# Attention setup reworked: W_o and W_uv split into bf16 pairs for the N product, PSUM banks reassigned, and first scores, exponents and N splits interleaved on PE, ACT and DVE

A Trainium2 kernel in raw Bass, reviewed for correctness before it was run.

## The reference

~~~python
import numpy as np
import jax
import jax.numpy as jnp
def _softmax(x, axis=-1):
    return jax.nn.softmax(x, axis=axis)
def _gelu(x):
    return jax.nn.gelu(x, approximate=True)
def _silu(x):
    return jax.nn.silu(x)
def _sigmoid(x):
    return jax.nn.sigmoid(x)
def _layernorm(x, axis=-1, eps=1e-05):
    m = jnp.mean(x, axis=axis, keepdims=True)
    v = jnp.var(x, axis=axis, keepdims=True)
    return (x - m) / jnp.sqrt(v + eps)
def _scatter_add(tgt, idx, src, axis=0):
    return tgt.at[idx].add(src)
def _segment_sum(src, seg, n):
    return jax.ops.segment_sum(src, seg, n)
kernel_name = 'mk_macaron_d1_jaxref_r8_b28879'
def setup_inputs(seed: int=0):
    np.random.seed(seed)
    _w = jnp.asarray
    def _L0_attn_setup():
        import jax, jax.numpy as jnp
        import numpy as np
        D_MODEL = 256
        D_HEAD = 128
        N_HEADS = 16
        D_LATENT = 64
        B = 2
        S = 256
        key = jax.random.key(seed)
        ks = jax.random.split(key, 6)
        sc = 0.02
        return {'x': jax.random.normal(ks[0], (B, S, D_MODEL), jnp.float32), 'W_down': jax.random.normal(ks[1], (D_LATENT, D_MODEL), jnp.float32) * sc, 'W_uk': jax.random.normal(ks[2], (N_HEADS * D_HEAD, D_LATENT), jnp.float32) * sc, 'W_uv': jax.random.normal(ks[3], (N_HEADS * D_HEAD, D_LATENT), jnp.float32) * sc, 'W_q': jax.random.normal(ks[4], (N_HEADS * D_HEAD, D_MODEL), jnp.float32) * sc, 'W_o': jax.random.normal(ks[5], (D_MODEL, N_HEADS * D_HEAD), jnp.float32) * sc}
    _L0_attn_in = _L0_attn_setup()
    def _L0_ffn_setup():
        import jax, jax.numpy as jnp
        import numpy as np
        import math
        NUM_EXPERTS = 12
        TOP_K = 2
        CAP_FACTOR = 1.25
        key = jax.random.key(seed)
        k0, k1, k2, k3, k4 = jax.random.split(key, 5)
        B, S, H, F = (4, 512, 256, 32)
        hidden_states = jax.random.normal(k0, (B, S, H), jnp.float32)
        gate_w = jax.random.normal(k1, (NUM_EXPERTS, H), jnp.float32) * 0.02
        w1 = jax.random.normal(k2, (NUM_EXPERTS, F, H), jnp.float32) * 0.02
        w2 = jax.random.normal(k3, (NUM_EXPERTS, H, F), jnp.float32) * 0.02
        w3 = jax.random.normal(k4, (NUM_EXPERTS, F, H), jnp.float32) * 0.02
        return dict(hidden_states=hidden_states, gate_w=gate_w, w1=w1, w2=w2, w3=w3)
    _L0_ffn_in = _L0_ffn_setup()
    _d = {'L0_attn_x': _L0_attn_in['x'], 'L0_attn_W_down': _L0_attn_in['W_down'], 'L0_attn_W_uk': _L0_attn_in['W_uk'], 'L0_attn_W_uv': _L0_attn_in['W_uv'], 'L0_attn_W_q': _L0_attn_in['W_q'], 'L0_attn_W_o': _L0_attn_in['W_o'], 'L0_ffn_gate_w': _L0_ffn_in['gate_w'], 'L0_ffn_w1': _L0_ffn_in['w1'], 'L0_ffn_w2': _L0_ffn_in['w2'], 'L0_ffn_w3': _L0_ffn_in['w3']}
    _x0 = _d['L0_attn_x']
    _d['L0_attn_x'] = jax.random.normal(jax.random.fold_in(jax.random.key(seed), 1), (2, 512, 256), dtype=_x0.dtype)
    del _x0
    return _d
def reference(L0_attn_x, L0_attn_W_down, L0_attn_W_uk, L0_attn_W_uv, L0_attn_W_q, L0_attn_W_o, L0_ffn_gate_w, L0_ffn_w1, L0_ffn_w2, L0_ffn_w3):
    def _L0_attn_ref(x, W_down, W_uk, W_uv, W_q, W_o):
        import jax, jax.numpy as jnp
        import numpy as np
        D_MODEL = 256
        D_HEAD = 128
        N_HEADS = 16
        D_LATENT = 64
        B = 2
        S = 256
        b, s, _ = x.shape
        h, dh = (N_HEADS, D_HEAD)
        latents = x @ W_down.T
        keys = latents @ W_uk.T
        values = latents @ W_uv.T
        q = (x @ W_q.T).reshape(b, s, h, dh).transpose(0, 2, 1, 3)
        k = keys.reshape(b, s, h, dh).transpose(0, 2, 1, 3)
        v = values.reshape(b, s, h, dh).transpose(0, 2, 1, 3)
        scores = jnp.einsum('bhqd,bhkd->bhqk', q, k) / jnp.sqrt(jnp.float32(dh))
        causal = jnp.tril(jnp.ones((s, s), dtype=bool))
        scores = jnp.where(causal, scores, -jnp.inf)
        attn = jax.nn.softmax(scores, axis=-1)
        ctx = jnp.einsum('bhqk,bhkd->bhqd', attn, v)
        ctx = ctx.transpose(0, 2, 1, 3).reshape(b, s, h * dh)
        return ctx @ W_o.T
    def _L0_ffn_ref(hidden_states, gate_w, w1, w2, w3):
        import jax, jax.numpy as jnp
        import numpy as np
        import math
        NUM_EXPERTS = 12
        TOP_K = 2
        CAP_FACTOR = 1.25
        B, S, H = hidden_states.shape
        T = B * S
        E = gate_w.shape[0]
        cap = math.ceil(T / E * CAP_FACTOR)
        x = hidden_states.reshape(T, H)
        logits = x @ gate_w.T
        probs = jax.nn.softmax(logits, axis=-1)
        rw, sel = jax.lax.top_k(probs, TOP_K)
        rw = rw / rw.sum(axis=-1, keepdims=True)
        ar_cap = jnp.arange(cap)
        ar_flat = jnp.arange(TOP_K * T, dtype=jnp.int32)
        def per_expert(e, we1, we2, we3):
            mask = sel.T == e
            fm = mask.ravel()
            pos = jnp.cumsum(fm) - 1
            slot_idx = jnp.where(fm & (pos < cap), pos, cap)
            buf = jnp.zeros(cap + 1, jnp.int32).at[slot_idx].set(ar_flat)
            flat = buf[:cap]
            valid = ar_cap < fm.sum()
            tok = flat % T
            slot = flat // T
            xs = x[tok]
            h = jax.nn.silu(xs @ we1.T * (xs @ we3.T)) @ we2.T
            w = jnp.where(valid, rw[tok, slot], 0.0)
            return (tok, h * w[:, None])
        toks, contribs = jax.vmap(per_expert)(jnp.arange(E), w1, w2, w3)
        out = jnp.zeros((T, H), x.dtype).at[toks.ravel()].add(contribs.reshape(-1, H))
        return out.reshape(B, S, H)
    x = L0_attn_x
    x = x + 0.5 * _L0_ffn_ref(_layernorm(x, axis=-1), L0_ffn_gate_w, L0_ffn_w1, L0_ffn_w2, L0_ffn_w3)
    x = x + _L0_attn_ref(_layernorm(x, axis=-1), L0_attn_W_down, L0_attn_W_uk, L0_attn_W_uv, L0_attn_W_q, L0_attn_W_o)
    x = x + 0.5 * _L0_ffn_ref(_layernorm(x, axis=-1), L0_ffn_gate_w, L0_ffn_w1, L0_ffn_w2, L0_ffn_w3)
    return x
_drawn_inputs = setup_inputs
def setup_inputs(seed=0):
    import zlib
    import numpy as np
    out = dict(_drawn_inputs(seed))
    spreads = {}
    factors = {'L0_attn_W_down': 7.206,
     'L0_attn_W_uk': 8.0,
     'L0_attn_W_uv': 6.324,
     'L0_attn_W_q': 8.0,
     'L0_attn_W_o': 6.436,
     'L0_ffn_gate_w': 8.0,
     'L0_ffn_w1': 8.0,
     'L0_ffn_w2': 8.0,
     'L0_ffn_w3': 8.0}
    for name, (base, spread) in spreads.items():
        noise = np.random.default_rng([zlib.crc32(name.encode()), seed]).standard_normal(out[name].shape)
        drawn = base * np.exp(spread * noise) if base else spread * noise
        out[name] = jnp.asarray(drawn.astype(out[name].dtype))
    for name, factor in factors.items():
        out[name] = (out[name] * factor).astype(out[name].dtype)
    return out
~~~

## The kernel before

This version passed the check below.

Parts that the change does not touch are left out, as marked.

~~~python
import concourse.bass as bass
from concourse import mybir
from contextlib import ExitStack
def bass_macaron_moe_mla_moe(
    nc: bass.Bass,
    x_in: bass.AP,
    W_down: bass.AP,
    W_uk: bass.AP,
    W_uv: bass.AP,
    W_q: bass.AP,
    W_o: bass.AP,
    gate_w: bass.AP,
    w1: bass.AP,
    w2: bass.AP,
    w3: bass.AP,
    out: bass.AP,
):
    F32 = mybir.dt.float32
    BF16 = mybir.dt.bfloat16
    FP16 = mybir.dt.float16
    I32 = mybir.dt.int32
    ALU = mybir.AluOpType
    ACT = mybir.ActivationFunctionType
    AX = mybir.AxisListType
    P = 128
    B, SEQ, D = x_in.shape
    T = B * SEQ
    NB = T // P
    SB = SEQ // P
    DC = D // P
    HALF = T // 2
    HB = HALF // P
    E, F, _ = w1.shape
    EF = E * F
    FC = EF // P
    EPC = P // F
    CAP = -(-T * 5 // (E * 4))
    LAT = W_down.shape[0]
    H = W_uk.shape[0] // P
    NP = H // 2
    SCALE = 1.0 / float(P) ** 0.5
    EPS = 1e-5
    HUGE = 1.5e38
    HEAD_UNITS = [[(0, 2, 0), (0, 0, 3 * P)], [(0, 3, 0)], [(0, 1, 0), (1, 1, 2 * P)],
                  [(1, 2, 0), (1, 0, 3 * P)], [(1, 3, 0)]]
    HU = len(HEAD_UNITS)
    UNITS = 2 * HU
    SEQ_DONE = {2: 0, 4: 1}
    SCORE_BANK = [0, 1, 2, 0, 1, 2, 0, 1, 2, 1]
    HELD_BY = [-4, -1, -2, 0, 1, 2, 3, 4, 5, 7]
# ... lines 51 to 53 left out
    with ctx:
        def sb(name, shape, dt):
            return ctx.enter_context(nc.sbuf_tensor(name, shape, dt))
        def sem(name):
            return ctx.enter_context(nc.semaphore(name))
# ... lines 59 to 66 left out
        X = sb("X", [P, NB, D], F32)
# ... lines 68 to 105 left out
        w3T = [sb("w3T_hi", [P, DC, EF], BF16), sb("w3T_lo", [P, DC, EF], BF16)]
        w2T = [sb("w2T_hi", [P, FC, D], BF16), sb("w2T_lo", [P, FC, D], BF16)]
        wdT = [sb("wdT_hi", [P, DC, 2, LAT], BF16), sb("wdT_lo", [P, DC, 2, LAT], BF16)]
        wuk = sb("wuk", [P, H, LAT], F32)
        wuv = sb("wuv", [P, H, LAT], F32)
        wqo = sb("wqo", [P, 2, H * D], F32)
        wq = wqo[:, 0, :].rearrange("p (h d) -> p h d", h=H)
        wo = wqo[:, 1, :].rearrange("p (c n) -> p c n", c=DC)
        uc = wqo[:, :, :].rearrange("p a n -> p (a n)").bitcast(BF16).rearrange("p (h t) -> p h t", h=H)
        woT_buf = sb("woT_buf", [P, H * D], F32)
        woT = woT_buf[:, :].rearrange("p (h d) -> p h d", h=H)
        c_hi = woT_buf[:, :].bitcast(BF16).rearrange("p (n c) -> p n c", n=NB)
        c_lo = ffn_buf[:, :, :].rearrange("p a n -> p (a n)").bitcast(BF16).rearrange("p (n c) -> p n c", n=NB)
        Mq = [sb("Mq_hi", [P, DC, H, LAT], BF16), sb("Mq_lo", [P, DC, H, LAT], BF16)]
        Nv = [sb("Nv_hi", [P, NP, D], BF16), sb("Nv_lo", [P, NP, D], BF16)]
        latT_hi = sb("latT_hi", [P, T], BF16)
        latT_lo = sb("latT_lo", [P, T], BF16)
        lat = sb("lat", [P, NB, 2 * LAT + 1], BF16)
        stage = sb("stage", [P, 2, 2, T], BF16)
        prob = sb("prob", [P, 2, SEQ], F32)
        pT_hi = sb("pT_hi", [P, 2, SEQ], FP16)
# ... lines 127 to 130 left out
        bank = [ctx.enter_context(nc.psum_tensor(f"bank{i}", [P, 512], F32)) for i in range(8)]
        ld = {n: sem(f"ld_{n}") for n in ("x0", "x1", "gate", "w1", "w3", "w2", "wd", "wq", "wuk", "wuv", "wo")}
        consts = sem("consts")
        ones_ready = sem("ones_ready")
# ... lines 135 to 158 left out
        y_ps = [sem(f"y_ps{i}") for i in range(2)]
        x_added = [sem(f"x_added{i}") for i in range(3)]
        w_ps = sem("w_ps")
        w_hi = sem("w_hi")
        w_lo = sem("w_lo")
        m_ps = sem("m_ps")
        m_hi = sem("m_hi")
        m_lo = sem("m_lo")
        woT_ps = sem("woT_ps")
        woT_ready = sem("woT_ready")
        n_ps = sem("n_ps")
        n_hi = sem("n_hi")
        n_lo = sem("n_lo")
        lat_ps = sem("lat_ps")
        lat_hi = sem("lat_hi")
        lat_lo = sem("lat_lo")
        u_ps = sem("u_ps")
        u_hi = sem("u_hi")
        u_lo = sem("u_lo")
# ... lines 178 to 206 left out
        N_W = 2 * DC + 3
        GATE_AT = D + DC * LAT
        def tokens(t):
            return slice(t * HALF, (t + 1) * HALF)
        def blk(n):
            return slice(n * P, (n + 1) * P)
        def beyond(i, j):
            return isinstance(i, int) and i * UNITS + j >= NP * UNITS
        @block.sync
        def _(sp):
            sp.dma_start(X[:, 0:HB // 2, :], x_d[:, 0:HB // 2, :]).then_inc(ld["x0"], 16)
            sp.dma_start(w3n[:, :, :], w3.rearrange("e f d -> (e f) d").rearrange("(j p) d -> p j d", p=P)).then_inc(ld["w3"], 16)
            sp.dma_start(gaten[:, :], gate_w).then_inc(ld["gate"], 16)
            for c in range(DC):
                sp.dma_start(w2n[:, c, :].rearrange("p (e f) -> p e f", e=E),
                             w2[:, blk(c), :].rearrange("e p f -> p e f")).then_inc(ld["w2"], 16)
            sp.dma_start(wdn[:, :], W_down).then_inc(ld["wd"], 16)
            sp.dma_start(wq, W_q.rearrange("(h p) d -> p h d", p=P)).then_inc(ld["wq"], 16)
            sp.dma_start(wuk[:, :, :], W_uk.rearrange("(h p) l -> p h l", p=P)).then_inc(ld["wuk"], 16)
            sp.dma_start(wo, W_o.rearrange("(c p) n -> p c n", p=P)).then_inc(ld["wo"], 16)
            sp.dma_start(wuv[:, :, :], W_uv.rearrange("(h p) l -> p h l", p=P)).then_inc(ld["wuv"], 16)
            sp.wait_ge(woT_ready, 8)
            with sp.Fori(0, NP) as i:
                for t in range(2):
                    sp.wait_ge(u_lo, i * 2 + (t + 1))
                    for side in range(2):
                        for part in range(2):
                            sp.dma_start(uc[LAT * part:LAT * (part + 1), bass.ds(i * 2 + side, 1), tokens(t)],
                                         stage[LAT * side:LAT * (side + 1), 0, part:part + 1, tokens(t)]).then_inc(u_moved[t], 16)
            for n in range(NB):
                sp.wait_ge(x_added[2], n + 1)
                sp.dma_start(out_d[:, n, :], X[:, n, :]).then_inc(stored, 16)
            sp.wait_ge(stored, 16 * NB)
        @block.gpsimd
        def _(pool):
            nc.gpsimd.memset(onesb[:, :], 1.0).then_inc(ones_ready, 1)
            nc.gpsimd.memset(ident[:, :], 0.0)
            nc.gpsimd.memset(tri[:, :], 1.0)
            nc.gpsimd.memset(maskneg[:, :], 0.0)
            nc.gpsimd.memset(sel[:, :, :], 0.0)
            nc.gpsimd.memset(lat[:, :, LAT:LAT + 1], 1.0)
            nc.gpsimd.iota(rank_i[:, :, :], pattern=[[0, NB], [-1, E]], base=E, channel_multiplier=0).then_inc(const_step, 1)
            pool.wait_ge(const_step, 1)
            nc.gpsimd.affine_select(out=ident[:, :], in_=ident[:, :], compare_op=ALU.not_equal, fill=1.0,
                                    base=0, pattern=[[-1, P]], channel_multiplier=1)
# ... lines 252 to 256 left out
            nc.gpsimd.affine_select(out=sel[:, :, :], in_=sel[:, :, :], compare_op=ALU.not_equal, fill=1.0,
                                    base=0, pattern=[[EPC, FC], [1, EPC], [0, F]], channel_multiplier=-1).then_inc(const_step, 1)
            pool.wait_ge(const_step, 2)
            nc.gpsimd.tensor_copy(identb[:, :], ident[:, :])
            nc.gpsimd.affine_select(out=sel[:, :, :], in_=sel[:, :, :], compare_op=ALU.not_equal, fill=1.0,
                                    base=E, pattern=[[EPC, FC], [1, EPC], [0, F]], channel_multiplier=-1).then_inc(consts, 1)
            def ffn(L):
                k = 0
                for t in range(2):
                    for c in range(DC):
                        k += 1
                        pool.wait_ge(xThi_ready[2 * L] if t else xT_32[L], k)
                        nc.gpsimd.tensor_tensor(xT_lo[:, c, tokens(t)], xT[:, c, tokens(t)], xT_hi[:, c, tokens(t)],
                                                ALU.subtract).then_inc(xTlo_ready[2 * L], 1)
                for s in (0, 1, 3):
                    t, j = divmod(s, FC)
                    pool.wait_ge(hThi_ready[L], s + 1)
                    nc.gpsimd.tensor_tensor(hT_lo[:, j, tokens(t)], g[:, j, tokens(t)], hT_hi[:, j, tokens(t)],
                                            ALU.subtract).then_inc(hTlo_pool[L], 1)
            ffn(0)
            pool.wait_ge(n_hi, 4)
            with pool.Fori(0, H - 1) as h:
                for b in range(B):
                    pool.wait_ge(ctx_free, h * B + (B + b + 1))
                    nc.gpsimd.tensor_copy(c_hi[:, SB * b:SB * (b + 1), bass.ts(h, LAT)], cst[:, b, :, :]).then_inc(chi_ready, 1)
                    pool.wait_ge(chi_ready, h * B + (b + 1))
                    nc.gpsimd.tensor_tensor(c_lo[:, SB * b:SB * (b + 1), bass.ts(h, LAT)], cst[:, b, :, :],
                                            c_hi[:, SB * b:SB * (b + 1), bass.ts(h, LAT)], ALU.subtract).then_inc(clo_ready, 1)
            ffn(1)
        @block.scalar
        def _(act):
            act.dma_start(X[:, HB // 2:HB, :], x_d[:, HB // 2:HB, :]).then_inc(ld["x0"], 16)
            act.dma_start(w1n[:, :, :], w1.rearrange("e f d -> (e f) d").rearrange("(j p) d -> p j d", p=P)).then_inc(ld["w1"], 16)
            act.dma_start(X[:, HB:NB, :], x_d[:, HB:NB, :]).then_inc(ld["x1"], 16)
            def layernorm_std(i, t):
                act.wait_ge(var_ready[i], t + 1)
                half = slice(t * HB, (t + 1) * HB)
                nc.scalar.activation(std[:, half], ve[:, half], ACT.Sqrt).then_inc(std_ready[i], 1)
            def split_xT(L, t):
                for c in range(DC):
                    act.wait_ge(xT_32[L] if t else xT_ps[2 * L], DC * t + c + 1)
                    nc.scalar.copy(xT_hi[:, c, tokens(t)], xT[:, c, tokens(t)] if t else bank[6 + c][:, :]).then_inc(xThi_ready[2 * L], 1)
                if t == 0:
                    for c in range(DC):
                        nc.scalar.copy(xT[:, c, tokens(t)], bank[6 + c][:, :]).then_inc(xT_32[L], 1)
            def ffn(L):
                def copy_h1(s):
                    act.wait_ge(h_ps[L], s + 1)
                    if s >= 2:
                        act.wait_ge(z_ready[L], s - 1)
                    nc.scalar.copy(h1c[:, s % 2, :], bank[2 * (s % 2)][:, :]).then_inc(h1_ready[L], 1)
                def silu(s):
                    t, j = divmod(s, FC)
                    act.wait_ge(z_ready[L], s + 1)
                    nc.scalar.activation(g[:, j, tokens(t)], g[:, j, tokens(t)], ACT.Silu).then_inc(silu_ready[L], 1)
                def split_h(s):
                    t, j = divmod(s, FC)
                    act.wait_ge(hw_ready[L], s + 1)
                    nc.scalar.copy(hT_hi[:, j, tokens(t)], g[:, j, tokens(t)]).then_inc(hThi_ready[L], 1)
                copy_h1(0)
                copy_h1(1)
                split_xT(L, 1)
                silu(0)
                silu(1)
                act.wait_ge(dlt_ready[L], 1)
                nc.scalar.activation(e2[:, :], dlt[:, :], ACT.Exp).then_inc(e2_ready[L], 1)
                copy_h1(2)
# ... lines 324 to 333 left out
                for s in range(3, 2 * FC):
                    split_h(s)
            layernorm_std(0, 0)
            for k, (src, dst) in enumerate(weight_splits()):
                act.wait_ge(w_ps, N_W if k >= N_W - 2 else k + 1)
                nc.scalar.copy(dst[0], src).then_inc(w_hi, 1)
                if k == 2 * DC - 1:
                    split_xT(0, 0)
            layernorm_std(0, 1)
            ffn(0)
            for k in range(4):
                act.wait_ge(m_ps, k + 1)
                c, hg = divmod(k, 2)
                nc.scalar.activation(Mq[0][:, c, 8 * hg:8 * hg + 8, :].rearrange("p h l -> p (h l)"), bank[4 + k][:, :],
                                     ACT.Copy, scale=SCALE).then_inc(m_hi, 1)
            layernorm_std(1, 0)
            layernorm_std(1, 1)
            for k in range(8):
                act.wait_ge(woT_ps, k + 1)
                nc.scalar.copy(woT[:, 2 * k:2 * k + 2, :].rearrange("p h d -> p (h d)"), bank[k % 4][:, :]).then_inc(woT_ready, 1)
            for k in range(2 * DC):
                t, c = divmod(k, DC)
                act.wait_ge(xT_ps[1], k + 1)
                nc.scalar.copy(xT_hi[:, c, tokens(t)], bank[k][:, :]).then_inc(xThi_ready[1], 1)
            def split_queries(i, t):
                if not isinstance(i, int):
                    act.wait_ge(u_moved[t], i * 64)
                act.wait_ge(u_ps, i * 2 + (t + 1))
                nc.scalar.copy(stage[:, 0, 0, tokens(t)], bank[7][:, :]).then_inc(u_hi, 1)
            def exponent(i, j):
                u = j % UNITS
                act.wait_ge(max_ready, i * UNITS + (j + 1))
                for n, (b, q, at) in enumerate(HEAD_UNITS[u % HU]):
                    cols = slice(at, at + P * (q + 1))
                    last = nc.scalar.activation(prob[:, u % 2, cols], bank[SCORE_BANK[u]][:, cols], ACT.Exp,
                                                bias=nmax[:, u, n:n + 1])
                last.then_inc(prob_ready, 1)
            def split(i, j):
                act.wait_ge(pT_ps, i * UNITS + (j + 1))
                nc.scalar.copy(pT_hi[:, j % 2, :], bank[3 + j % 2][:, :]).then_inc(pThi_ready, 1)
            def attention_step(i, j, queries=True):
                if not beyond(i, j + 3):
                    exponent(i, j + 3)
                if queries and j in (1, 3):
                    split_queries(i + 1, j // 2)
                if not beyond(i, j + 2):
                    split(i, j + 2)
            split_queries(0, 0)
            for t in range(2):
                act.wait_ge(lat_ps, t + 1)
                nc.scalar.copy(latT_hi[:, tokens(t)], bank[4 + t][:, :]).then_inc(lat_hi, 1)
            act.wait_ge(lat_ps, 3)
            nc.scalar.copy(lat[:, :, 0:LAT], bank[6][:, :].rearrange("p (n l) -> p n l", n=NB)).then_inc(lat_hi, 1)
            split_queries(0, 1)
            for k in range(4):
                act.wait_ge(n_ps, k + 1)
                nc.scalar.copy(Nv[0][:, 2 * k:2 * k + 2, :].rearrange("p h d -> p (h d)"), bank[k][:, :]).then_inc(n_hi, 1)
            exponent(0, 0)
            exponent(0, 1)
            split(0, 0)
            exponent(0, 2)
            split(0, 1)
            attention_step(0, 0)
            with act.Fori(0, NP - 1) as i:
                for j in range(1, UNITS + 1):
                    attention_step(i, j)
            for j in range(1, UNITS):
                attention_step(NP - 1, j, queries=False)
                if j in (UNITS - 2, UNITS - 1):
                    b = j - (UNITS - 2)
                    act.wait_ge(ctx_free, (H - 1) * B + B + b + 1)
                    nc.scalar.copy(c_hi[:, SB * b:SB * (b + 1), (H - 1) * LAT:H * LAT], cst[:, b, :, :]).then_inc(chi_last, 1)
            def context_hi(r, waited):
                act.wait_ge(cT_ps, waited)
                nc.scalar.copy(stage[:, r, 0, :], bank[2 * r][:, :].bitcast(BF16)).then_inc(cThi_ready, 1)
            context_hi(0, 1)
            with act.Fori(0, NB // 2 - 1) as i:
                context_hi(1, i * 2 + 2)
                context_hi(0, i * 2 + 3)
# ... lines 413 to 418 left out
        def _(dve):
# ... lines 420 to 424 left out
            def variances(i, t):
                half = range(HB * t, HB * (t + 1))
                if i == 0:
                    dve.wait_ge(ld[f"x{t}"], 16 * (2 - t))
                for n in half:
                    last = nc.vector.bn_stats(st[:, n, :], X[:, n, :])
# ... lines 431 to 434 left out
                nc.vector.tensor_scalar_add(ve[:, HB * t:HB * (t + 1)], mv[:, HB * t:HB * (t + 1), 1], EPS).then_inc(var_ready[i], 1)
            def normalise_tokens(i, t):
                dve.wait_ge(std_ready[i], t + 1)
                link(nc.vector.reciprocal(rstd[:, HB * t:HB * (t + 1)], std[:, HB * t:HB * (t + 1)]))
                for n in range(HB * t, HB * (t + 1)):
                    nc.vector.tensor_scalar(xn[:, n, :], X[:, n, :], mv[:, n, 0:1], rstd[:, n:n + 1],
                                            ALU.subtract, ALU.mult).then_inc(xn_ready[i], 1)
            def copy_xT(L):
                for c in range(DC):
                    dve.wait_ge(xT_ps[2 * L], DC + c + 1)
                    nc.vector.tensor_copy(xT[:, c, tokens(1)], bank[4 + c][:, :]).then_inc(xT_32[L], 1)
            def split_weights(ks):
                for k, (src, dst) in enumerate(weight_splits()):
                    if k in ks:
                        dve.wait_ge(w_hi, N_W if k >= N_W - 2 else k + 1)
                        nc.vector.tensor_tensor(dst[1], src, dst[0], ALU.subtract).then_inc(w_lo, 1)
            def over_experts(v):
                return v.unsqueeze(2).to_broadcast([P, NB, E])
# ... lines 453 to 458 left out
            def ffn(L):
# ... lines 460 to 470 left out
                def split_h(s):
                    t, j = divmod(s, FC)
                    dve.wait_ge(hThi_ready[L], s + 1)
                    nc.vector.tensor_tensor(hT_lo[:, j, tokens(t)], g[:, j, tokens(t)], hT_hi[:, j, tokens(t)],
                                            ALU.subtract).then_inc(hTlo_dve[L], 1)
                product(0)
                product(1)
# ... lines 478 to 482 left out
                choose(l2[:, :, :], 1)
                nc.vector.tensor_tensor(dlt[:, :], top[:, 1, :], top[:, 0, :], ALU.subtract).then_inc(dlt_ready[L], 1)
                dve.wait_ge(dlt_ready[L], 1)
                dve.wait_ge(e2_ready[L], 1)
# ... lines 487 to 501 left out
                nc.vector.tensor_tensor(wgt_hl[:, :, 1, :], wgt[:, :, :], wgt_hl[:, :, 0, :],
                                        ALU.subtract).then_inc(wgt_ready[L], 1)
                product(2)
                dve.wait_ge(wgtT_ps[L], 1)
# ... lines 506 to 522 left out
            variances(0, 0)
            normalise_tokens(0, 0)
            split_weights(range(2 * DC))
            variances(0, 1)
            split_weights(range(2 * DC, N_W))
            nc.vector.tensor_copy(gateT[:, :, :], bank[5][:, GATE_AT:GATE_AT + DC * E].rearrange("p (c e) -> p c e", c=DC)).then_inc(w_lo, 1)
            normalise_tokens(0, 1)
            copy_xT(0)
            dve.wait_ge(consts, 1)
            ffn(0)
            variances(1, 0)
            variances(1, 1)
            for k in range(4):
                dve.wait_ge(m_hi, k + 1)
                c, hg = divmod(k, 2)
                hi, lo = (m[:, c, 8 * hg:8 * hg + 8, :].rearrange("p h l -> p (h l)") for m in Mq)
                nc.vector.scalar_tensor_tensor(out=lo, in0=bank[4 + k][:, :], scalar=SCALE, in1=hi,
                                               op0=ALU.mult, op1=ALU.subtract).then_inc(m_lo, 1)
            normalise_tokens(1, 0)
            normalise_tokens(1, 1)
            for k in range(2 * DC):
                t, c = divmod(k, DC)
                dve.wait_ge(xThi_ready[1], k + 1)
                nc.vector.tensor_tensor(xT_lo[:, c, tokens(t)], bank[k][:, :], xT_hi[:, c, tokens(t)],
                                        ALU.subtract).then_inc(xTlo_ready[1], 1)
            def split_queries(i, t):
                dve.wait_ge(u_hi, i * 2 + (t + 1))
                nc.vector.tensor_tensor(stage[:, 0, 1, tokens(t)], bank[7][:, :], stage[:, 0, 0, tokens(t)],
                                        ALU.subtract).then_inc(u_lo, 1)
            def row_max(i, j):
                u = j % UNITS
                dve.wait_ge(s_ps, i * UNITS + (j + 1))
                parts = HEAD_UNITS[u % HU]
                src = bank[SCORE_BANK[u]]
                if len({q for _, q, _ in parts}) == 1:
                    last = nc.vector.tensor_reduce(nmax[:, u, 0:len(parts)], src[:, :].rearrange("p (a n) -> p a n", a=len(parts)),
                                                   AX.X, ALU.max, negate=True)
                else:
                    for n, (b, q, at) in enumerate(parts):
                        last = nc.vector.tensor_reduce(nmax[:, u, n:n + 1], src[:, at:at + P * (q + 1)], AX.X, ALU.max, negate=True)
                last.then_inc(max_ready, 1)
            def split(i, j):
                dve.wait_ge(pThi_ready, i * UNITS + (j + 1))
                nc.vector.tensor_tensor(pT_lo[:, j % 2, :], bank[3 + j % 2][:, :], pT_hi[:, j % 2, :],
                                        ALU.subtract).then_inc(pTlo_ready, 1)
            def normalise(i, side, b):
                src = bank[5 + b][:, 0:SB * (LAT + 1)].rearrange("p (q l) -> p q l", q=SB)
                dve.wait_ge(ctx_ps, i * (2 * B) + (side * B + b + 1))
                nc.vector.reciprocal(rsum[:, b, :], src[:, :, LAT]).then_inc(rsum_ready, 1)
                dve.wait_ge(clo_ready, i * (2 * B) + (side * B + 1 + b))
                dve.wait_ge(rsum_ready, i * (2 * B) + (side * B + b + 1))
                nc.vector.tensor_tensor(cst[:, b, :, :], src[:, :, 0:LAT],
                                        rsum[:, b, :].unsqueeze(2).to_broadcast([P, SB, LAT]), ALU.mult).then_inc(ctx_free, 1)
            def attention_step(i, j, queries=True):
                if not beyond(i, j + 1):
                    split(i, j + 1)
                if queries and j in (1, 3):
                    split_queries(i + 1, j // 2)
                if not beyond(i, j + 4):
                    row_max(i, j + 4)
                side, unit = divmod(j - 1, HU)
                if j and unit in SEQ_DONE:
                    normalise(i, side, SEQ_DONE[unit])
            split_queries(0, 0)
            for t in range(2):
                dve.wait_ge(lat_hi, t + 1)
                nc.vector.tensor_tensor(latT_lo[:, tokens(t)], bank[4 + t][:, :], latT_hi[:, tokens(t)],
                                        ALU.subtract).then_inc(lat_lo, 1)
            dve.wait_ge(lat_hi, 3)
            nc.vector.tensor_tensor(lat[:, :, LAT + 1:2 * LAT + 1], bank[6][:, :].rearrange("p (n l) -> p n l", n=NB),
                                    lat[:, :, 0:LAT], ALU.subtract).then_inc(lat_lo, 1)
            split_queries(0, 1)
            for k in range(4):
                dve.wait_ge(n_hi, k + 1)
                hi, lo = (m[:, 2 * k:2 * k + 2, :].rearrange("p h d -> p (h d)") for m in Nv)
                nc.vector.tensor_tensor(lo, bank[k][:, :], hi, ALU.subtract).then_inc(n_lo, 1)
            nc.vector.memset(rsum[:, :, :], 0.0).then_inc(ctx_free, B)
            nc.vector.memset(cst[:, :, :, :], 0.0).then_inc(clo_ready, B)
            for j in range(4):
                row_max(0, j)
            split(0, 0)
            attention_step(0, 0)
            with dve.Fori(0, NP - 1) as i:
                for j in range(1, UNITS + 1):
                    attention_step(i, j)
            for j in range(1, UNITS + 1):
                attention_step(NP - 1, j, queries=False)
            for b in range(B):
                dve.wait_ge(chi_last, b + 1)
                nc.vector.tensor_tensor(c_lo[:, SB * b:SB * (b + 1), (H - 1) * LAT:H * LAT], cst[:, b, :, :],
                                        c_hi[:, SB * b:SB * (b + 1), (H - 1) * LAT:H * LAT], ALU.subtract).then_inc(clo_last, 1)
            def context_lo(r, waited):
                dve.wait_ge(cThi_ready, waited)
# ... lines 616 to 638 left out
        def _(pe):
            mm = nc.tensor.matmul
            def split_product(dst, left, right, K, start=True, stop=True):
                terms = [(0, 0, k) for k in range(K)] + [(0, 1, k) for k in range(K)] + [(1, 0, k) for k in range(K)]
                for n, (a, b, k) in enumerate(terms):
# ... lines 644 to 651 left out
            def ffn(L):
                def hidden(s, between=()):
# ... lines 654 to 659 left out
                    for part, wparts in ((0, (0, 1)), (1, (0,))):
                        if part:
                            pe.wait_ge(xTlo_ready[2 * L], DC * (t + 1))
                        for n, wT in enumerate((w1T, w3T)):
                            for w in wparts:
# ... lines 665 to 671 left out
                def spread(s):
                    t, j = divmod(s, FC)
                    if s >= 2:
                        pe.wait_ge(hw_ready[L], s - 1)
                    mm(bank[5 + 2 * (s % 2)][:, :], sel[:, j, :], wgtT[:, tokens(t)], start=True, stop=True).then_inc(wexp_ps[L], 1)
                if L == 0:
                    pe.wait_ge(w_lo, 2 * DC)
# ... lines 679 to 695 left out
                def positions():
                    pe.wait_ge(dlt_ready[L], 1)
                    picks = chosen[:, :, :, :].rearrange("p s n e -> p (s n e)")
                    G = 2 * NB
# ... lines 700 to 739 left out
            for n, (wn, key) in enumerate(((w1n, "w1"), (w3n, "w3"))):
                pe.wait_ge(ld[key], 16)
                for c in range(DC):
                    for j in range(FC):
                        last = nc.tensor.transpose(bank[2 * n + c][:, blk(j)], wn[:, j, blk(c)], ident[:, :])
                    last.then_inc(w_ps, 1)
            transpose_xn(0, 0, 6)
            pe.wait_ge(ld["w2"], 16 * DC)
            for j in range(FC):
                for c in range(DC):
                    at = (j % 2) * D + c * P
                    last = nc.tensor.transpose(bank[4 + j // 2][:, at:at + P], w2n[:, c, blk(j)], ident[:, :])
                if j >= 1:
                    last.then_inc(w_ps, 1)
            pe.wait_ge(ld["gate"], 16)
            pe.wait_ge(ld["wd"], 16)
            for c in range(DC):
                nc.tensor.transpose(bank[5][:, GATE_AT + c * E:GATE_AT + (c + 1) * E], gaten[:, blk(c)], ident[0:E, 0:E])
            for c in range(DC):
                last = nc.tensor.transpose(bank[5][:, D + c * LAT:D + (c + 1) * LAT], wdn[:, blk(c)], ident[0:LAT, 0:LAT])
            last.then_inc(w_ps, 1)
            ffn(0)
            pe.wait_ge(ld["wq"], 16)
            pe.wait_ge(ld["wuk"], 16)
            for k in range(4):
                c, hg = divmod(k, 2)
                for h in range(8):
                    last = mm(bank[4 + k][:, LAT * h:LAT * (h + 1)], wq[:, 8 * hg + h, blk(c)], wuk[:, 8 * hg + h, :], start=True, stop=True)
                last.then_inc(m_ps, 1)
            pe.wait_ge(x_added[0], NB)
            pe.wait_ge(ld["wo"], 16)
            for k in range(8):
                if k >= 4:
                    pe.wait_ge(woT_ready, k - 3)
                for h in range(2):
                    for c in range(DC):
                        at = D * h + P * c
                        last = nc.tensor.transpose(bank[k % 4][:, at:at + P], wo[:, c, blk(2 * k + h)], ident[:, :])
                last.then_inc(woT_ps, 1)
            pe.wait_ge(woT_ready, 8)
            for t in range(2):
                transpose_xn(1, t, DC * t)
            def queries(i, t):
                if not (isinstance(i, int) and t == 0):
                    pe.wait_ge(u_lo, i * 2 + t)
                split_product(bank[7][:, :],
                              lambda k: [m[:, k, bass.ds(i * 2, 2), :].rearrange("p h l -> p (h l)") for m in Mq],
                              lambda k: [xT_hi[:, k, tokens(t)], xT_lo[:, k, tokens(t)]], DC).then_inc(u_ps, 1)
            def scores(i, j):
                u = j % UNITS
                first_use = {0: 0, 2: 1}
# ... lines 791 to 795 left out
                dst = bank[SCORE_BANK[u]]
                for n, (b, q, at) in enumerate(HEAD_UNITS[u % HU]):
                    cols = slice(at, at + P * (q + 1))
                    keys = slice(SEQ * b, SEQ * b + P * (q + 1))
                    queries_of = uc[:, i * 2 + j // HU, SEQ * b + P * q:SEQ * b + P * (q + 1)]
# ... lines 801 to 811 left out
            def context(i, j):
# ... lines 813 to 816 left out
                for b, q, at in HEAD_UNITS[unit]:
                    dst = bank[5 + b][:, q * (LAT + 1):(q + 1) * (LAT + 1)]
                    for k in range(q + 1):
                        n = SB * b + k
                        p_hi, p_lo = (p[:, j % 2, at + P * k:at + P * (k + 1)] for p in (pT_hi, pT_lo))
                        mm(dst, p_hi, lat[:, n, 0:LAT + 1], start=(k == 0), stop=False)
                        mm(dst[:, 0:LAT], p_hi, lat[:, n, LAT + 1:2 * LAT + 1], start=False, stop=False)
                        last = mm(dst, p_lo, lat[:, n, 0:LAT + 1], start=False, stop=(k == q))
                if unit in SEQ_DONE:
                    last.then_inc(ctx_ps, 1)
            def attention_step(i, j, with_queries=True):
                if not beyond(i, j + 4):
                    scores(i, j + 4)
                if with_queries and j in (1, 3):
                    queries(i + 1, j // 2)
                context(i, j)
                if not beyond(i, j + 2):
                    transposes(i, j + 2)
            pe.wait_ge(xTlo_ready[1], 2 * DC)
            pe.wait_ge(m_lo, 4)
            queries(0, 0)
            for t in range(2):
                split_product(bank[4 + t][:, :],
                              lambda k: [w[:, k, :, :].rearrange("p r l -> p (r l)") for w in wdT],
                              lambda k: [xT_hi[:, k, tokens(t)], xT_lo[:, k, tokens(t)]], DC).then_inc(lat_ps, 1)
            for n in range(NB):
                last = split_product(bank[6][:, LAT * n:LAT * (n + 1)],
                                     lambda k: [xT_hi[:, k, blk(n)], xT_lo[:, k, blk(n)]],
                                     lambda k: [w[:, k, 0, :] for w in wdT], DC)
            last.then_inc(lat_ps, 1)
            queries(0, 1)
            pe.wait_ge(ld["wuv"], 16)
            for k in range(4):
                for h in range(4):
                    side = h % 2
                    last = mm(bank[k][LAT * side:LAT * (side + 1), D * (h // 2):D * (h // 2 + 1)],
                              wuv[:, 4 * k + h, :], woT[:, 4 * k + h, :], start=True, stop=True)
                last.then_inc(n_ps, 1)
            pe.wait_ge(lat_lo, 3)
            pe.wait_ge(n_lo, 4)
            for j in range(3):
                scores(0, j)
            transposes(0, 0)
            scores(0, 3)
            transposes(0, 1)
            attention_step(0, 0)
            with pe.Fori(0, NP - 1) as i:
                for j in range(1, UNITS + 1):
                    attention_step(i, j)
            for j in range(1, UNITS):
                attention_step(NP - 1, j, with_queries=False)
            pe.wait_ge(clo_ready, B * H)
            pe.wait_ge(clo_last, B)
            def transpose_context(r, n):
                for part, src in enumerate((c_hi, c_lo)):
                    for k in range(NP):
                        last = nc.tensor.transpose(bank[2 * r + part][:, :].bitcast(BF16)[:, blk(k)], src[:, n, blk(k)], identb[:, :])
                last.then_inc(cT_ps, 1)
            def project(r, waited):
                pe.wait_ge(cTlo_ready, waited)
                split_product(bank[4 + r][:, 0:D],
                              lambda k: [stage[:, r, part, blk(k)] for part in range(2)],
                              lambda k: [m[:, k, :] for m in Nv], NP).then_inc(attn_ps, 1)
            transpose_context(0, 0)
            with pe.Fori(0, NB // 2 - 1) as i:
# ... lines 882 to 890 left out
_INS = ['L0_attn_x', 'L0_attn_W_down', 'L0_attn_W_uk', 'L0_attn_W_uv', 'L0_attn_W_q', 'L0_attn_W_o',
        'L0_ffn_gate_w', 'L0_ffn_w1', 'L0_ffn_w2', 'L0_ffn_w3']
_OUTS = [((2, 512, 256), 'float32')]
def kernel(**inputs):
# ... lines 895 to 900 left out
    for name in _INS:
        a = _np.ascontiguousarray(inputs[name])
        arrays[f"in_{name}_dram"] = a
        args.append(nc.dram_tensor(f"in_{name}_dram", a.shape, _mybir.dt.from_np(a.dtype), kind="ExternalInput").ap())
    for i, (shape, dtype) in enumerate(_OUTS):
        dt = _mybir.dt.from_np(_np.dtype(dtype))
        args.append(nc.dram_tensor(f"out_{i}_dram", shape, dt, kind="ExternalOutput").ap())
# ... lines 908 to 912 left out
~~~

## The change

The fp32 matmuls that build N from W_uv and the transposed W_o become three-term bf16 hi/lo products, with `woT` split by ACT and DVE and `wuv` split on GpSimd. The W_o transposes move to banks 4 to 6 and are spread between the first query and latent products, so the layer-norm transposes can start at once in banks 0 to 3. The first three score units now run before N, which moves to banks 3 to 6. Their row maxima and exponents are interleaved with the N evacuation so that no engine waits for the whole setup.

~~~diff
--- before.py
+++ after.py
@@ -111,11 +111,12 @@
         wqo = sb("wqo", [P, 2, H * D], F32)
         wq = wqo[:, 0, :].rearrange("p (h d) -> p h d", h=H)
         wo = wqo[:, 1, :].rearrange("p (c n) -> p c n", c=DC)
         uc = wqo[:, :, :].rearrange("p a n -> p (a n)").bitcast(BF16).rearrange("p (h t) -> p h t", h=H)
-        woT_buf = sb("woT_buf", [P, H * D], F32)
-        woT = woT_buf[:, :].rearrange("p (h d) -> p h d", h=H)
-        c_hi = woT_buf[:, :].bitcast(BF16).rearrange("p (n c) -> p n c", n=NB)
+        woT_buf = sb("woT_buf", [P, 2, H * D], BF16)
+        woT = [woT_buf[:, part, :].rearrange("p (h d) -> p h d", h=H) for part in range(2)]
+        c_hi = woT_buf[:, :, :].rearrange("p a n -> p (a n)").rearrange("p (n c) -> p n c", n=NB)
+        wuv_hl = [sb("wuv_hi", [P, H, LAT], BF16), sb("wuv_lo", [P, H, LAT], BF16)]
         c_lo = ffn_buf[:, :, :].rearrange("p a n -> p (a n)").bitcast(BF16).rearrange("p (n c) -> p n c", n=NB)
         Mq = [sb("Mq_hi", [P, DC, H, LAT], BF16), sb("Mq_lo", [P, DC, H, LAT], BF16)]
         Nv = [sb("Nv_hi", [P, NP, D], BF16), sb("Nv_lo", [P, NP, D], BF16)]
         latT_hi = sb("latT_hi", [P, T], BF16)
@@ -164,9 +165,12 @@
         m_ps = sem("m_ps")
         m_hi = sem("m_hi")
         m_lo = sem("m_lo")
         woT_ps = sem("woT_ps")
-        woT_ready = sem("woT_ready")
+        woT_hi = sem("woT_hi")
+        woT_lo = sem("woT_lo")
+        wuv_hi = sem("wuv_hi")
+        wuv_lo = sem("wuv_lo")
         n_ps = sem("n_ps")
         n_hi = sem("n_hi")
         n_lo = sem("n_lo")
         lat_ps = sem("lat_ps")
@@ -224,9 +228,9 @@
             sp.dma_start(wq, W_q.rearrange("(h p) d -> p h d", p=P)).then_inc(ld["wq"], 16)
             sp.dma_start(wuk[:, :, :], W_uk.rearrange("(h p) l -> p h l", p=P)).then_inc(ld["wuk"], 16)
             sp.dma_start(wo, W_o.rearrange("(c p) n -> p c n", p=P)).then_inc(ld["wo"], 16)
             sp.dma_start(wuv[:, :, :], W_uv.rearrange("(h p) l -> p h l", p=P)).then_inc(ld["wuv"], 16)
-            sp.wait_ge(woT_ready, 8)
+            sp.wait_ge(woT_hi, 8)
             with sp.Fori(0, NP) as i:
                 for t in range(2):
                     sp.wait_ge(u_lo, i * 2 + (t + 1))
                     for side in range(2):
@@ -273,8 +277,12 @@
                     pool.wait_ge(hThi_ready[L], s + 1)
                     nc.gpsimd.tensor_tensor(hT_lo[:, j, tokens(t)], g[:, j, tokens(t)], hT_hi[:, j, tokens(t)],
                                             ALU.subtract).then_inc(hTlo_pool[L], 1)
             ffn(0)
+            pool.wait_ge(ld["wuv"], 16)
+            nc.gpsimd.tensor_copy(wuv_hl[0][:, :, :], wuv[:, :, :]).then_inc(wuv_hi, 1)
+            pool.wait_ge(wuv_hi, 1)
+            nc.gpsimd.tensor_tensor(wuv_hl[1][:, :, :], wuv[:, :, :], wuv_hl[0][:, :, :], ALU.subtract).then_inc(wuv_lo, 1)
             pool.wait_ge(n_hi, 4)
             with pool.Fori(0, H - 1) as h:
                 for b in range(B):
                     pool.wait_ge(ctx_free, h * B + (B + b + 1))
@@ -345,17 +353,20 @@
                 act.wait_ge(m_ps, k + 1)
                 c, hg = divmod(k, 2)
                 nc.scalar.activation(Mq[0][:, c, 8 * hg:8 * hg + 8, :].rearrange("p h l -> p (h l)"), bank[4 + k][:, :],
                                      ACT.Copy, scale=SCALE).then_inc(m_hi, 1)
-            layernorm_std(1, 0)
-            layernorm_std(1, 1)
-            for k in range(8):
-                act.wait_ge(woT_ps, k + 1)
-                nc.scalar.copy(woT[:, 2 * k:2 * k + 2, :].rearrange("p h d -> p (h d)"), bank[k % 4][:, :]).then_inc(woT_ready, 1)
+                if k < 2:
+                    layernorm_std(1, k)
             for k in range(2 * DC):
                 t, c = divmod(k, DC)
                 act.wait_ge(xT_ps[1], k + 1)
                 nc.scalar.copy(xT_hi[:, c, tokens(t)], bank[k][:, :]).then_inc(xThi_ready[1], 1)
+            def split_woT(k):
+                act.wait_ge(woT_ps, k + 1)
+                nc.scalar.copy(woT[0][:, 2 * k:2 * k + 2, :].rearrange("p h d -> p (h d)"), bank[4 + k % 3][:, :]).then_inc(woT_hi, 1)
+            def split_N(k):
+                act.wait_ge(n_ps, k + 1)
+                nc.scalar.copy(Nv[0][:, 2 * k:2 * k + 2, :].rearrange("p h d -> p (h d)"), bank[3 + k][:, :]).then_inc(n_hi, 1)
             def split_queries(i, t):
                 if not isinstance(i, int):
                     act.wait_ge(u_moved[t], i * 64)
                 act.wait_ge(u_ps, i * 2 + (t + 1))
@@ -377,22 +388,29 @@
                 if queries and j in (1, 3):
                     split_queries(i + 1, j // 2)
                 if not beyond(i, j + 2):
                     split(i, j + 2)
+            for k in range(3):
+                split_woT(k)
             split_queries(0, 0)
+            for k in range(3, 6):
+                split_woT(k)
             for t in range(2):
                 act.wait_ge(lat_ps, t + 1)
-                nc.scalar.copy(latT_hi[:, tokens(t)], bank[4 + t][:, :]).then_inc(lat_hi, 1)
+                nc.scalar.copy(latT_hi[:, tokens(t)], bank[t][:, :]).then_inc(lat_hi, 1)
+            split_queries(0, 1)
             act.wait_ge(lat_ps, 3)
-            nc.scalar.copy(lat[:, :, 0:LAT], bank[6][:, :].rearrange("p (n l) -> p n l", n=NB)).then_inc(lat_hi, 1)
-            split_queries(0, 1)
-            for k in range(4):
-                act.wait_ge(n_ps, k + 1)
-                nc.scalar.copy(Nv[0][:, 2 * k:2 * k + 2, :].rearrange("p h d -> p (h d)"), bank[k][:, :]).then_inc(n_hi, 1)
+            nc.scalar.copy(lat[:, :, 0:LAT], bank[2][:, :].rearrange("p (n l) -> p n l", n=NB)).then_inc(lat_hi, 1)
+            for k in range(6, 8):
+                split_woT(k)
             exponent(0, 0)
+            split_N(0)
             exponent(0, 1)
+            split_N(1)
+            exponent(0, 2)
+            split_N(2)
+            split_N(3)
             split(0, 0)
-            exponent(0, 2)
             split(0, 1)
             attention_step(0, 0)
             with act.Fori(0, NP - 1) as i:
                 for j in range(1, UNITS + 1):
@@ -537,15 +555,23 @@
                 c, hg = divmod(k, 2)
                 hi, lo = (m[:, c, 8 * hg:8 * hg + 8, :].rearrange("p h l -> p (h l)") for m in Mq)
                 nc.vector.scalar_tensor_tensor(out=lo, in0=bank[4 + k][:, :], scalar=SCALE, in1=hi,
                                                op0=ALU.mult, op1=ALU.subtract).then_inc(m_lo, 1)
-            normalise_tokens(1, 0)
-            normalise_tokens(1, 1)
+                if k < 2:
+                    normalise_tokens(1, k)
             for k in range(2 * DC):
                 t, c = divmod(k, DC)
                 dve.wait_ge(xThi_ready[1], k + 1)
                 nc.vector.tensor_tensor(xT_lo[:, c, tokens(t)], bank[k][:, :], xT_hi[:, c, tokens(t)],
                                         ALU.subtract).then_inc(xTlo_ready[1], 1)
+            def split_woT(k):
+                dve.wait_ge(woT_hi, k + 1)
+                hi, lo = (w[:, 2 * k:2 * k + 2, :].rearrange("p h d -> p (h d)") for w in woT)
+                nc.vector.tensor_tensor(lo, bank[4 + k % 3][:, :], hi, ALU.subtract).then_inc(woT_lo, 1)
+            def split_N(k):
+                dve.wait_ge(n_hi, k + 1)
+                hi, lo = (m[:, 2 * k:2 * k + 2, :].rearrange("p h d -> p (h d)") for m in Nv)
+                nc.vector.tensor_tensor(lo, bank[3 + k][:, :], hi, ALU.subtract).then_inc(n_lo, 1)
             def split_queries(i, t):
                 dve.wait_ge(u_hi, i * 2 + (t + 1))
                 nc.vector.tensor_tensor(stage[:, 0, 1, tokens(t)], bank[7][:, :], stage[:, 0, 0, tokens(t)],
                                         ALU.subtract).then_inc(u_lo, 1)
@@ -582,25 +608,30 @@
                     row_max(i, j + 4)
                 side, unit = divmod(j - 1, HU)
                 if j and unit in SEQ_DONE:
                     normalise(i, side, SEQ_DONE[unit])
+            for k in range(3):
+                split_woT(k)
             split_queries(0, 0)
+            for k in range(3, 6):
+                split_woT(k)
             for t in range(2):
                 dve.wait_ge(lat_hi, t + 1)
-                nc.vector.tensor_tensor(latT_lo[:, tokens(t)], bank[4 + t][:, :], latT_hi[:, tokens(t)],
+                nc.vector.tensor_tensor(latT_lo[:, tokens(t)], bank[t][:, :], latT_hi[:, tokens(t)],
                                         ALU.subtract).then_inc(lat_lo, 1)
+            split_queries(0, 1)
             dve.wait_ge(lat_hi, 3)
-            nc.vector.tensor_tensor(lat[:, :, LAT + 1:2 * LAT + 1], bank[6][:, :].rearrange("p (n l) -> p n l", n=NB),
+            nc.vector.tensor_tensor(lat[:, :, LAT + 1:2 * LAT + 1], bank[2][:, :].rearrange("p (n l) -> p n l", n=NB),
                                     lat[:, :, 0:LAT], ALU.subtract).then_inc(lat_lo, 1)
-            split_queries(0, 1)
-            for k in range(4):
-                dve.wait_ge(n_hi, k + 1)
-                hi, lo = (m[:, 2 * k:2 * k + 2, :].rearrange("p h d -> p (h d)") for m in Nv)
-                nc.vector.tensor_tensor(lo, bank[k][:, :], hi, ALU.subtract).then_inc(n_lo, 1)
+            for k in range(6, 8):
+                split_woT(k)
             nc.vector.memset(rsum[:, :, :], 0.0).then_inc(ctx_free, B)
             nc.vector.memset(cst[:, :, :, :], 0.0).then_inc(clo_ready, B)
-            for j in range(4):
+            for j in range(3):
                 row_max(0, j)
+                split_N(j)
+            split_N(3)
+            row_max(0, 3)
             split(0, 0)
             attention_step(0, 0)
             with dve.Fori(0, NP - 1) as i:
                 for j in range(1, UNITS + 1):
@@ -766,20 +797,21 @@
                 for h in range(8):
                     last = mm(bank[4 + k][:, LAT * h:LAT * (h + 1)], wq[:, 8 * hg + h, blk(c)], wuk[:, 8 * hg + h, :], start=True, stop=True)
                 last.then_inc(m_ps, 1)
             pe.wait_ge(x_added[0], NB)
+            for t in range(2):
+                transpose_xn(1, t, DC * t)
             pe.wait_ge(ld["wo"], 16)
-            for k in range(8):
-                if k >= 4:
-                    pe.wait_ge(woT_ready, k - 3)
+            def transpose_W_o(k):
+                if k < 3:
+                    pe.wait_ge(m_lo, k + 1)
+                else:
+                    pe.wait_ge(woT_lo, k - 2)
                 for h in range(2):
                     for c in range(DC):
                         at = D * h + P * c
-                        last = nc.tensor.transpose(bank[k % 4][:, at:at + P], wo[:, c, blk(2 * k + h)], ident[:, :])
+                        last = nc.tensor.transpose(bank[4 + k % 3][:, at:at + P], wo[:, c, blk(2 * k + h)], ident[:, :])
                 last.then_inc(woT_ps, 1)
-            pe.wait_ge(woT_ready, 8)
-            for t in range(2):
-                transpose_xn(1, t, DC * t)
             def queries(i, t):
                 if not (isinstance(i, int) and t == 0):
                     pe.wait_ge(u_lo, i * 2 + t)
                 split_product(bank[7][:, :],
@@ -831,32 +863,41 @@
                     queries(i + 1, j // 2)
                 context(i, j)
                 if not beyond(i, j + 2):
                     transposes(i, j + 2)
-            pe.wait_ge(xTlo_ready[1], 2 * DC)
+            for k in range(3):
+                transpose_W_o(k)
             pe.wait_ge(m_lo, 4)
+            pe.wait_ge(xTlo_ready[1], DC)
             queries(0, 0)
+            for k in range(3, 6):
+                transpose_W_o(k)
             for t in range(2):
-                split_product(bank[4 + t][:, :],
+                pe.wait_ge(xTlo_ready[1], DC * (t + 1))
+                split_product(bank[t][:, :],
                               lambda k: [w[:, k, :, :].rearrange("p r l -> p (r l)") for w in wdT],
                               lambda k: [xT_hi[:, k, tokens(t)], xT_lo[:, k, tokens(t)]], DC).then_inc(lat_ps, 1)
+            queries(0, 1)
             for n in range(NB):
-                last = split_product(bank[6][:, LAT * n:LAT * (n + 1)],
+                last = split_product(bank[2][:, LAT * n:LAT * (n + 1)],
                                      lambda k: [xT_hi[:, k, blk(n)], xT_lo[:, k, blk(n)]],
                                      lambda k: [w[:, k, 0, :] for w in wdT], DC)
             last.then_inc(lat_ps, 1)
-            queries(0, 1)
-            pe.wait_ge(ld["wuv"], 16)
+            for k in range(6, 8):
+                transpose_W_o(k)
+            pe.wait_ge(lat_lo, 3)
+            for j in range(3):
+                scores(0, j)
+            pe.wait_ge(wuv_lo, 1)
             for k in range(4):
+                pe.wait_ge(woT_lo, (2, 7, 8, 8)[k])
                 for h in range(4):
                     side = h % 2
-                    last = mm(bank[k][LAT * side:LAT * (side + 1), D * (h // 2):D * (h // 2 + 1)],
-                              wuv[:, 4 * k + h, :], woT[:, 4 * k + h, :], start=True, stop=True)
+                    last = split_product(bank[3 + k][LAT * side:LAT * (side + 1), D * (h // 2):D * (h // 2 + 1)],
+                                         lambda _: [w[:, 4 * k + h, :] for w in wuv_hl],
+                                         lambda _: [w[:, 4 * k + h, :] for w in woT], 1)
                 last.then_inc(n_ps, 1)
-            pe.wait_ge(lat_lo, 3)
             pe.wait_ge(n_lo, 4)
-            for j in range(3):
-                scores(0, j)
             transposes(0, 0)
             scores(0, 3)
             transposes(0, 1)
             attention_step(0, 0)
~~~

## The check

The check is the build for the chip, then a run in the instruction-level simulator with its race detector on. The run must end, and the outputs must be finite and agree with the reference within bounds. The ways it can end:

A. it passes
B. a data race: two accesses to the same memory (SBUF, PSUM or DRAM) that nothing orders, a PSUM bank conflict among them
C. a semaphore race: a wait that different increments can meet, or an increment or clear that is not ordered with a wait and can change what the wait sees
D. deadlock or hang: instructions wait on each other for ever, whether the build finds the cycle, the simulator stops, or the run times out
E. NaN or inf turns up in an output or on the way
F. wrong values: finite, but they differ from the reference by more than the check allows
G. a read of memory that was never written or still holds another tile's data, or an access out of bounds
H. the build refuses the kernel: no space, an operand or instruction that the hardware rules do not allow, or a check of the builder such as low-precision accumulation
I. the chip stops the program with an error

## The review, before the run

**PSUM banks.**
- Banks 0-3 take the layer-norm transposes after `x_added[0]`, the condition under which W_o used them before.
- Banks 4-6 take W_o transposes 0-2 after `m_lo` k+1. Transposes 3-7 wait `woT_lo` k-2, which is the DVE read of the bank's previous user. Safe.
- `latT` goes to banks 0 and 1 behind `xTlo_ready[1]` 2 and 4, and `lat` to bank 2 behind 4. Scores follow `lat_lo` 3. Safe.
- N goes to bank 3+k behind `woT_lo` (2, 7, 8, 8). N needs heads ready at 2, 4, 6, 8. The last W_o users of banks 4, 5, 6 finish at 7, 8, 6. Both conditions hold, and bank 3 is free after `xTlo_ready[1]` 4.
- `transposes` and `context` take banks 3-6 only after `n_lo` 4.
- Each N group finishes its three matmuls before the next start. The PSUM page's rule that a start clears written bits over a bank and its quadrants therefore harms nothing.

**Semaphores and deadlock.**
- PE, ACT and DVE visit W_o 0-2, query 0, W_o 3-5, latT, query 1, lat, W_o 6-7 in the same order.
- `sp.wait_ge(woT_hi, 8)` is met before scores need `u_moved`, and it protects `wo` from `uc`.
- `max_ready`, `n_hi` and `n_lo` interleave without a cycle. DVE reaches `split_N(3)` before `row_max(0, 3)`.
- `wuv_lo` follows pool's `ffn(0)`.

**SBUF reuse.**
- `c_hi` over `woT_buf` is guarded by pool's `n_hi` 4, which implies all N matmuls and `woT_lo` 8.
- `wuv_hl` adds 4 KiB per partition, which looks affordable.

**The `prob` ring: least trust.**
`prob` is `[P, 2, SEQ]` and `exponent` writes `prob[:, u % 2, cols]`, so units 0 and 2 share slot 0. No semaphore in `exponent` protects that slot. The only guard is ACT's order: `split(j)` waits `pT_ps` j+1, meaning PE has read unit j, before `exponent(j+2)`.

The old prologue kept this order with `split(0, 0)` and then `exponent(0, 2)`. The new one runs `exponent(0, 2)`, `split_N(2)`, `split_N(3)` and only then `split(0, 0)`.

PE issues `transposes(0, 0)` after `pe.wait_ge(n_lo, 4)`. That needs `n_hi` 4, hence ACT's `split_N(3)`, hence `exponent(0, 2)`. The overwrite therefore always precedes the read. This is an ordered lost value and not a race, so the race detector has nothing to report. Later steps restore the order, so only unit 0 of head 0 is corrupted.

**What the corruption yields.**
Unit 0 holds (b0, q2) in columns 0-383 and (b0, q0) in 384-511. Unit 2 holds (b0, q1) in 0-255 and (b1, q1) in 256-511.
- The q2 rows still contain a probability of 1, so they come out wrong but finite.
- The q0 rows receive only the diagonal key block of (b1, q1), normalised against a maximum over earlier keys as well.

Scores have a standard deviation near 7.5: q about 2.56 and k about 2.95 per element, with the 128-term dot divided by √128. The maximum over about 129 keys is near 19.6. Row 0 has one visible entry, and it falls below e^-17.3, where fp16 rounds to zero, about 60% of the time. Rows 1, 2 and 3 do so at about 40, 30 and 20%.

`pT_hi` is FP16. If `pT_lo`, whose declaration is left out, is FP16 too, at least one row sum is very probably exactly zero. Then `nc.vector.reciprocal(rsum...)` gives inf, and 0·inf in `cst` gives NaN that reaches those tokens' outputs. If `pT_lo` is bf16, the sums stay tiny but nonzero. The result is then finite and wrong, by far more than rounding.

**Numerics otherwise.** Three bf16 terms keep N near 16 bits, which is enough.

Chances: A 2%, B 4%, C 1%, D 1%, E 50%, F 39%, G 1%, H 2%, I 0%.

Forecast: E.

## The result

The version produced NaN or inf.

~~~text
NonfiniteError: rsum has 128 nonfinite elements, 0.390625%
~~~

## The repair

A later version passed the same check. Against the failing version:

~~~diff
--- before.py
+++ after.py
@@ -400,22 +400,22 @@
             split_queries(0, 1)
             act.wait_ge(lat_ps, 3)
             nc.scalar.copy(lat[:, :, 0:LAT], bank[2][:, :].rearrange("p (n l) -> p n l", n=NB)).then_inc(lat_hi, 1)
             for k in range(6, 8):
                 split_woT(k)
             exponent(0, 0)
             split_N(0)
             exponent(0, 1)
             split_N(1)
-            exponent(0, 2)
             split_N(2)
             split_N(3)
             split(0, 0)
+            exponent(0, 2)
             split(0, 1)
             attention_step(0, 0)
             with act.Fori(0, NP - 1) as i:
                 for j in range(1, UNITS + 1):
                     attention_step(i, j)
             for j in range(1, UNITS):
                 attention_step(NP - 1, j, queries=False)
                 if j in (UNITS - 2, UNITS - 1):
                     b = j - (UNITS - 2)
~~~

## Which parts matter

Each of these was run through the same check:

- only the part of the repair at lines 409 to 409 (from `exponent(0, 2)`) of the failing version: deadlocked ("DeadlockException: Deadlock detected! / simulate(): machine quiescent with 18 timeline(s) still parked — deadlock: /   core 0 I-1022: parked on SemWait { wait: SyncWait { sync_type: semaphore, id: 197, ant_name: Some("pThi_ready"), wait_mode: sem_ge_imm, wait_value: Some(80), wait_reg: None }, receive_overhead_ns: 7 }")
- only the part of the repair at lines 413 to 413 (from `split(0, 1)`) of the failing version: failed with a data race ("RaceCondition: Single-core race (core 0) / READ(prob) without proper synchronization with prior op WRITE(prob) which is Activation instruction #71, but this READ is only synchronized with Activation instructions through #70. / Prior Instruction I-391 : ACT Activation wait:S[max_ready]>=3 out=[dt.float32@prob_set:[[1024, 128], [1, 256]]] in=[dt.float32@bank2_set:[[512, 128], [1, 256]], dt.float32@nmax_set+4:[[20, 128], [1, 1]], 1, 0] func=ActivationFunctionType.Exp ")

## Why

**The fault.** `prob` is `[P, 2, SEQ]`, and `exponent` writes `prob[:, u % 2, cols]`, so units 0 and 2 share slot 0. Nothing in `exponent` waits for the slot's last reader, because it waits only on `max_ready`. The slot is protected by ACT's own order: `split(i, j)` waits `pT_ps` at `i * UNITS + (j + 1)`, so it cannot run before PE has transposed unit j. The prologue of the version that passed ran `split(0, 0)` and then `exponent(0, 2)`. The failing version ran `exponent(0, 2)`, `split_N(2)`, `split_N(3)`, then `split(0, 0)`.

**Order of events.** The overwrite is forced.
1. PE runs `pe.wait_ge(n_lo, 4)` before `transposes(0, 0)`.
2. The fourth `n_lo` comes from DVE's `split_N(3)`, which waits `n_hi` 4.
3. The fourth `n_hi` comes from ACT's `split_N(3)`, which stands after `exponent(0, 2)`.

PE therefore always transposes slot 0 holding unit 2. All accesses are ordered, so the race detector had nothing to report.

**Arithmetic of the inf.**
- Unit 0 keeps (b0, q0) in columns 384-511. Unit 2 writes (b1, q1) into 256-511, so those columns now hold q1's diagonal key block.
- Its exponents are taken against a maximum that also covers the 128 earlier keys. An early row has one or a few visible entries there, all of which can lie far below that maximum.
- `pT_hi` is FP16. A probability below about e^-17.3 rounds to zero in it, and the remainder vanishes too if `pT_lo` is FP16.
- The ones column of `lat` then sums to zero, and `nc.vector.reciprocal(rsum[:, b, :], src[:, :, LAT])` gives inf. `rsum` is the tensor the tool named.

**The repair.** It is one move: `exponent(0, 2)` goes from before `split_N(2)` to after `split(0, 0)`. ACT then waits for PE's read of unit 0 before writing unit 2. This cures the lost value and does not merely silence the check. No cycle arises: in the lines shown, `split_N(2)`, `split_N(3)` and PE's step to `transposes(0, 0)` need nothing from unit 2's exponent, and the repaired version ran to its end. The move changes nothing else, so the bank assignments, the `woT` and `wuv` splits and the DVE and PE prologues stand unchanged in a version that passed.

**The halves.** Neither half works alone.
- *Deletion only.* Unit 2's exponent is never issued, so `prob_ready` gets 79 increments for 80 units.
  - The shown wait, `pThi_ready` at 80, is DVE's `split(NP - 1, 9)`, reached in `attention_step(NP - 1, 8, queries=False)`.
  - Its increment would come from ACT's `split(NP - 1, 9)`, in `attention_step(NP - 1, 7, queries=False)`, which waits `pT_ps` 80 from PE's `transposes(NP - 1, 9)`.
  - DVE therefore waits for ACT and ACT for PE. PE's wait lies in lines left out, presumably `prob_ready` at 80.
- *Insertion only.* `exponent(0, 2)` is issued twice. The first copy's increment can already meet PE's wait for unit 2 (in lines left out, presumably `prob_ready` at 3), so PE reads slot 0 with no order against the second copy. The printed write fits either copy: `max_ready` at 3, `bank2`, `nmax_set+4`, 256 columns of slot 0. The copy that nothing orders is the second. This version also still overwrote unit 0, but the race stopped it first.

**Not settled.**
- 128 elements at 0.390625% implies a total of 32768. The code's uses of `rsum` suggest 128·2·4 = 1024 values, but the read in `normalise`, `rsum[:, b, :]` broadcast to `[P, SB, LAT]`, covers 128·4·64 = 32768. Each row sum then counts 64 times, so the 128 elements would be 2 row sums; the message does not say which rows.
- No line shown gives the dtype of `pT_lo`. That the sum was zero rather than NaN is inferred.

## On a chip

Yes. By the code, ACT's program order and the `n_lo` wait put unit 2's write before PE's read on a chip as well, so head 0's rows in blocks q0 and q2 of sequence 0 would be computed from the wrong probabilities. Nothing shown states what the chip's reciprocal returns for zero, so whether the output is inf, NaN or finite and wrong there is not known.

## The review in hindsight

The review was right in cause and letter. The deciding step was to ask what guards `prob[:, u % 2, cols]`, to find only ACT's order of `split` before `exponent`, and to compare the two prologues: "The new one runs `exponent(0, 2)`, `split_N(2)`, `split_N(3)` and only then `split(0, 0)`."

It then followed `pe.wait_ge(n_lo, 4)` back through `n_hi` to ACT. That showed the overwrite to be ordered, which ruled out a race from this overwrite and left E or F for it.

The choice between E and F rested on FP16 rounding and on the dtype of `pT_lo`, whose declaration is left out; the review said so and split its chances. It expected inf from `nc.vector.reciprocal(rsum...)`, which is the tensor the tool named. Its row-by-row probabilities are estimates that the tool's count neither confirms nor refutes.

## What to carry to other kernels

When a software pipeline's prologue is reordered, list every ring buffer whose reuse is guarded only by one engine's instruction order, and check that the wait for the consumer's release of use n still stands before the write of use n + depth, which takes the same slot. A chain of waits can force the overwrite, in which case the race detector has no unordered access to report there, and the run may show the fault in its values alone. When repairing, move the step whole: here dropping it deadlocked, and repeating it gave a data race.
